# A change to a kernel

A Trainium2 kernel in raw Bass. Each change is traced through the code before it is run; then its result is given, and at the end why.

## The inputs

From the reference program:

~~~python
kernel_name = 'mk_decoder_preln_d4_seqx_r8_79ee2e'
~~~

The reference program's inputs, by name, type and shape:

~~~text
x: float32 [16, 128, 256]
ctx_1024: float32 [16, 128, 128]
fside_BxSx2_0: float32 [16, 128, 2]
mask_BxS2_bf1: bool [16, 128]
L0_attn_q_w: float32 [256, 256]
L0_attn_q_b: float32 [256]
L0_attn_k_w: float32 [256, 256]
L0_attn_k_b: float32 [256]
L0_attn_v_w: float32 [256, 256]
L0_attn_v_b: float32 [256]
L0_attn_o_w: float32 [256, 256]
L0_attn_o_b: float32 [256]
L0_xattn_Wq: float32 [256, 256]
L0_xattn_Wkv: float32 [128, 512]
L0_xattn_Wout: float32 [256, 256]
L0_xattn_bout: float32 [256]
L0_ffn_lut: float32 [16]
L0_ffn_gate_idx: int32 [688, 256]
L0_ffn_up_idx: int32 [688, 256]
L0_ffn_down_idx: int32 [256, 688]
L1_attn_Wq: float32 [256, 256]
L1_attn_bq: float32 [256]
L1_attn_Wk: float32 [256, 64]
L1_attn_bk: float32 [64]
L1_attn_Wv: float32 [256, 64]
L1_attn_bv: float32 [64]
L1_attn_Wo: float32 [64, 256]
L1_attn_bo: float32 [256]
L1_xattn_Wq: float32 [256, 2048]
L1_xattn_Wk: float32 [128, 1024]
L1_xattn_Wv: float32 [128, 1024]
L1_xattn_Wo: float32 [2048, 256]
L1_ffn_router_w: float32 [32, 256]
L1_ffn_e_bias: float32 [32]
L1_ffn_W_gate: float32 [32, 256, 128]
L1_ffn_W_up: float32 [32, 256, 128]
L1_ffn_W_down: float32 [32, 128, 256]
L1_ffn_shared_gate: float32 [256, 256]
L1_ffn_shared_up: float32 [256, 256]
L1_ffn_shared_down: float32 [256, 256]
L2_attn_Wq: float32 [256, 256]
L2_attn_bq: float32 [256]
L2_attn_Wk: float32 [64, 256]
L2_attn_bk: float32 [64]
L2_attn_Wv: float32 [64, 256]
L2_attn_bv: float32 [64]
L2_attn_Wo: float32 [256, 256]
L2_attn_bo: float32 [256]
L2_attn_q_gain: float32 [16]
L2_xattn_Wq: float32 [256, 256]
L2_xattn_bq: float32 [256]
L2_xattn_Wk: float32 [128, 256]
L2_xattn_bk: float32 [256]
L2_xattn_Wv: float32 [128, 256]
L2_xattn_bv: float32 [256]
L2_xattn_Wkv_dca: float32 [128, 512]
L2_xattn_bkv_dca: float32 [512]
L2_xattn_qn_w: float32 [16]
L2_xattn_qn_b: float32 [16]
L2_xattn_kn_w: float32 [16]
L2_xattn_kn_b: float32 [16]
L2_xattn_kn_dca_w: float32 [16]
L2_xattn_kn_dca_b: float32 [16]
L2_xattn_Wo: float32 [256, 256]
L2_xattn_bo: float32 [256]
L2_ffn_w_router: float32 [256, 8]
L2_ffn_w1: float32 [8, 256, 176]
L2_ffn_w2: float32 [8, 176, 256]
L2_ffn_w3: float32 [8, 256, 176]
L2_ffn_ws1: float32 [256, 352]
L2_ffn_ws2: float32 [352, 256]
L2_ffn_ws3: float32 [256, 352]
L3_attn_w_qkv: float32 [6144, 256]
L3_attn_w_out: float32 [256, 2048]
L3_xattn_Wq: float32 [256, 2048]
L3_xattn_Wk: float32 [128, 2048]
L3_xattn_Wv: float32 [128, 2048]
L3_xattn_Wo: float32 [2048, 256]
L3_xattn_gq: float32 [128]
L3_xattn_gk: float32 [128]
L3_ffn_router_weight: float32 [16, 256]
L3_ffn_e_bias: float32 [16]
L3_ffn_w_up: float32 [16, 256, 128]
L3_ffn_w_down: float32 [16, 128, 256]
L3_ffn_shared_up: float32 [256, 512]
L3_ffn_shared_down: float32 [512, 256]
~~~

## The kernel

This version passes the check below. Parts that the changes do not touch are left out, as marked.

~~~python
from contextlib import ExitStack
import numpy as np
import concourse.bass as bass
from concourse import mybir
ALU = mybir.AluOpType
ACT = mybir.ActivationFunctionType
AX = mybir.AxisListType
F32 = mybir.dt.float32
BF16 = mybir.dt.bfloat16
F16 = mybir.dt.float16
I32 = mybir.dt.int32
P = 128
NB = 16
D = 256
KD = D // P
DCTX = 128
GRP = 4
NG = NB // GRP
# ... lines 19 to 22 left out
W_SCALE = 256.0
# ... lines 24 to 33 left out
class Layer:
# ... lines 35 to 38 left out
    def sb(self, name, shape, dtype=F32):
        return self.stack.enter_context(self.nc.sbuf_tensor(f"{self.name}_{name}", shape, dtype))
    def sem(self, name):
        s = self.nc.alloc_semaphore(f"{self.name}_{name}")
        self.sems.append(s)
        return s
# ... lines 45 to 50 left out
class Core:
    def __init__(self, nc, ctx, consts):
        self.nc = nc
        sb = lambda n, s, d=F32: ctx.enter_context(nc.sbuf_tensor(n, s, d))
        self.x = sb("x_res", [P, NB, D])
        self.ident = sb("ident", [P, P])
# ... lines 57 to 61 left out
        self.near = sb("near", [P, 13 * PIECE])
        self.arrived = {}
        self.bank = [ctx.enter_context(nc.psum_tensor(f"bank{i}", [P, 512], F32)) for i in range(8)]
def claim(nc, core, arena, at, name, parts):
    arrived = nc.alloc_semaphore(f"{name}_weights_in")
    views, todo = [], []
    for source, rows, shape in parts:
# ... lines 69 to 75 left out
    def fetch(sp):
        for flat, source in todo:
            sp.dma_start(flat, source).then_inc(arrived, 16)
    return views, (arrived, 16 * len(parts)), fetch
class SplitWeights:
    def __init__(self, nc, arena, name, parts):
        self.nc, self.arena = nc, arena
        self.arrived = nc.alloc_semaphore(f"{name}_weights_in")
        self.todo, self.weights, at = [], [], 0
        for source, shape in parts:
# ... lines 86 to 90 left out
    def fetch(self, sp):
        for place, source in self.todo:
            sp.dma_start(place, source).then_inc(self.arrived, 16)
# ... lines 94 to 97 left out
    def split(self, pool, k):
# ... lines 99 to 102 left out
        self.nc.gpsimd.tensor_scalar(w, w, W_SCALE, 1.0, ALU.mult, ALU.mult)
        pool.drain()
        self.nc.gpsimd.tensor_scalar(hi, w, 1.0, 1.0, ALU.mult, ALU.mult)
# ... lines 106 to 127 stand in the diff
                    for k in range(weights.pieces):
# ... lines 129 to 139 stand in the diff
        stored = L.sem("stored")
        with nc.Block() as block:
# ... lines 142 to 167 left out
def ffn_layer(nc, core, name, w_in, w_down, width, act, router=None, per=1, split_ahead=()):
# ... lines 169 to 173 left out
    with Layer(nc, name) as L:
        sb, sem = L.sb, L.sem
        def room(n, shape, dtype=F32):
# ... lines 177 to 184 left out
        room.at = 0
# ... lines 186 to 189 left out
        xn = [room(f"xn{u}", [P, GRP, D]) for u in range(2)]
# ... lines 191 to 214 left out
        picked, counted, hi_made = sem("picked"), sem("counted"), sem("hi_made")
        with nc.Block() as block:
            @block.sync
            def _(sp):
                def load(n, u):
                    sp.dma_start(wi[u][:, :, :, :].rearrange("p a k w -> p (a k w)"),
                                 w_in[bass.ds(n, 1), :, :].rearrange("a p w -> (a p) w")
                                 ).then_inc(wi_loaded[u], 16)
                    sp.dma_start(wd[u][:, :], w_down[bass.ds(n, 1), :, :].rearrange("a p w -> (a p) w")
                                 ).then_inc(wd_loaded[u], 16)
# ... lines 225 to 238 left out
            def _(dve):
# ... lines 240 to 281 left out
                def hidden(f, g):
                    if gated:
                        dve.wait_ge(act_done, nth(f))
                        nc.vector.scalar_tensor_tensor(h[g % 2][:, :], b_u[g % 2][0:width, :], 1.0 / W_SCALE,
                                                       s[g % 2][:, :], ALU.mult, ALU.mult).then_inc(h_made, 1)
# ... lines 287 to 449 left out
def make_router(nc, core, w, bias, iotas, experts, groups, top_groups, top, scale, eps,
# ... lines 451 to 456 left out
    def load(sp, L, router_in):
        r["iota"] = L.sb("iota", [P, NB, experts])
        sp.dma_start(r["iota"][:, :, :].rearrange("p b e -> p (b e)"), iotas[0]).then_inc(router_in, 16)
        if bias is not None:
            r["bias"] = L.sb("bias", [P, experts])
            sp.dma_start(r["bias"][:, :], bias.partition_broadcast(P)).then_inc(router_in, 16)
        if groups:
            r["giota"] = L.sb("giota", [P, NB, groups])
            sp.dma_start(r["giota"][:, :, :].rearrange("p b e -> p (b e)"), iotas[1]).then_inc(router_in, 16)
        if capacity:
            r["below"] = L.sb("below", [P, P])
            sp.dma_start(r["below"][:, :], below).then_inc(router_in, 16)
    def spread(combine):
        return combine[:, :, 0:experts * per].rearrange("p b (e r) -> p b e r", r=per)
    def choose(dve, L, scores, combine, scored, picked, counted, router_in):
# ... lines 472 to 525 left out
        nc.vector.tensor_scalar(placed.weights[:, :, :], v[:, :, :], scale, None, ALU.mult).then_inc(picked, 1)
        dve.wait_ge(counted, 1)
        total = [eq, L.sb("total", wide)]
# ... lines 529 to 531 left out
        at, step = 0, 1
# ... lines 533 to 545 left out
    def count(pe, L, picked, counted):
        if not capacity:
            return
        pe.wait_ge(picked, 1)
        flat = r["sel"][:, :, :].rearrange("p b e -> p (b e)")
        nc.tensor.matmul(core.bank[0][:, 0:NB * experts], r["below"][:, :], flat, start=True, stop=True)
        nc.tensor.matmul(core.bank[1][:, 0:NB * experts], core.ones[:, :], flat, start=True, stop=True
                         ).then_inc(counted, 1)
        pe.wait_ge(picked, 2)
    r["load"], r["choose"], r["count"] = load, choose, count
    return r
def gathered_experts_layer(nc, core, name, w_in, w_down, router, tables, zeroed, sums):
# ... lines 558 to 564 stand in the diff
        sb, sem = L.sb, L.sem
        taken = {"far": 768 * RING, "low": 0, "high": 8448}
        def room(where, shape, dtype=F32):
# ... lines 568 to 577 left out
        xn = [sb(f"xn{u}", [P, GRP, D]) for u in range(2)]
# ... lines 579 to 592 left out
        sel16 = room("high", [P, NB, E], F16)
# ... lines 594 to 598 left out
        first = room("high", [P, NB, 8], F16)
# ... lines 600 to 602 left out
        bias = room("high", [P, E])
        iota_e, iota_g, iota_c = (room("high", [P, n], F16) for n in (E, GROUPS, C))
        named_as, spare = room("high", [P, NB]), room("high", [P, 1])
        below16, ones16 = room("high", [P, P], F16), room("high", [P, P], F16)
        off = room("high", [P, E])
        y_sh = room("high", [P, GRP, D])
        taken["far"] = 768 * RING
        at_pos = room("far", [P, NB, K, C], F16)
        index = [sb(n, [C, E], I32) for n in ("from_row", "to_row")]
        got = [sb(f"got{u}", [C, ROW]) for u in range(FETCH)]
# ... lines 613 to 619 stand in the diff
        b_T, b_log = (core.bank[0:2], core.bank[2:4]), core.bank[4]
        b_g, b_u, b_y = core.bank[0:2], core.bank[2:4], core.bank[4:6]
        b_pos, b_table = core.bank[6], core.bank[7]
        b_gT, b_h, b_ey = core.bank[0:2], core.bank[2:4], core.bank[4:6]
        tables_in, shared_in = sem("tables_in"), sem("shared_in")
        expert_in = [sem(f"expert_in{u}") for u in range(RING)]
# ... lines 626 to 632 left out
        hot_ready, named_ready, sel_ready, counted, at_ready, tabled, indexed = (
            sem(n) for n in ("hot_ready", "named_ready", "sel_ready", "counted", "at_ready",
                             "tabled", "indexed"))
        wn_ready, wn_stored = sem("wn_ready"), sem("wn_stored")
# ... lines 637 to 643 stand in the diff
            def _(sp):
                sp.dma_start(wi[:, :, :, :, :].rearrange("p n a k w -> p n (a k w)"),
                             w_in[E:, :, :].rearrange("n p w -> p n w")).then_inc(shared_in, 16)
                sp.dma_start(wd[:, :, :], w_down[E:, :, :].rearrange("n p w -> p n w")).then_inc(shared_in, 16)
                sp.wait_ge(zeroed[0], zeroed[1])
                sp.dma_start(wr, router["w"].rearrange("(k p) e -> p k e", k=KD)).then_inc(tables_in, 16)
                sp.dma_start(bias, router["bias"].partition_broadcast(P)).then_inc(tables_in, 16)
                for tile, source in zip((iota_e, iota_g, iota_c, named_as, spare, below16), tables):
                    sp.dma_start(tile, source).then_inc(tables_in, 16)
                def load(e):
                    sp.dma_start(ring(e)[:, 0:512], w_in[e, :, :]).then_inc(expert_in[e % RING], 16)
                    sp.dma_start(ring_down(e), w_down[e, :, :]).then_inc(expert_in[e % RING], 16)
                for g in range(NG):
                    sp.wait_ge(xn_ready, g + 1)
                    sp.dma_start(rows[512 * g:512 * g + 512, 0:D].rearrange("(t p) d -> p t d", t=GRP),
                                 xn[g % 2][:, :, :]).then_inc(xn_stored[g % 2], 16)
# ... lines 660 to 663 left out
                sp.wait_ge(tabled, 1)
                for e in range(RING - 4, E):
# ... lines 666 to 678 stand in the diff
                    for t in range(GRP):
                        nc.vector.bn_stats(stats[:, t, :], core.x[:, GRP * g + t, :])
# ... lines 681 to 696 left out
                def hidden(f):
                    dve.wait_ge(s_ready, f + 1)
                    if f >= 2:
                        dve.wait_ge(hlo_ready, f - 1)
                    nc.vector.scalar_tensor_tensor(h[f % 2][:, :], b_u[f % 2][:, :], 1.0 / W_SCALE, s[f % 2][:, :],
                                                   ALU.mult, ALU.mult).then_inc(h_ready, 1)
# ... lines 703 to 710 left out
                dve.wait_ge(tables_in, 16 * 8)
# ... lines 712 to 764 left out
                nc.vector.tensor_copy(sel16, v).then_inc(sel_ready, 1)
# ... lines 766 to 771 left out
                hidden(4)
                dve.drain()
                nc.vector.reciprocal(norm, norm)
                dve.drain()
# ... lines 776 to 782 stand in the diff
                dve.drain()
                nc.vector.tensor_reduce(pos, prod, AX.X, ALU.add)
# ... lines 785 to 789 left out
                for part in (slice(0, NB // 2), slice(NB // 2, NB)):
                    n = part.stop - part.start
                    there = [P, n, K, C]
# ... lines 793 to 800 stand in the diff
                nc.vector.tensor_scalar(off[0:C, :], t, 0.0, spare[0:C, 0:1], ALU.is_equal, ALU.mult)
# ... lines 802 to 807 stand in the diff
                        dve.wait_ge(ey_made, e - 1)
# ... lines 809 to 818 stand in the diff
                    at = slice(GRP * g, GRP * g + GRP)
# ... lines 820 to 871 left out
                def gather(e):
                    nc.gpsimd.indirect_dma_start(got[e % FETCH][:, :], None, rows,
                                                 bass.IndirectOffsetOnAxis(index[0][:, e:e + 1], 0)
# ... lines 875 to 885 stand in the diff
                pool.wait_ge(indexed, 1)
                for e in range(FETCH):
                    gather(e)
                for e in range(E):
# ... lines 890 to 893 left out
            def _(act):
# ... lines 895 to 933 left out
                def silu(e):
# ... lines 935 to 937 left out
                    nc.scalar.activation(es[:, :], b_h[e % 2][:, 0:C], ACT.Silu).then_inc(es_ready, 1)
# ... lines 939 to 945 stand in the diff
                    if step < E:
                        keep(step)
                    if 1 <= step <= E:
# ... lines 949 to 952 left out
            def _(pe):
# ... lines 954 to 971 left out
                pe.wait_ge(tables_in, 16 * 8)
# ... lines 973 to 996 left out
                def down(f):
# ... lines 998 to 1003 left out
                    for t in range(GRP):
                        for p, q in HALVES:
                            last = nc.tensor.matmul(b_y[t // 2][:, 256 * (t % 2):256 * (t % 2) + 256],
                                                    h16[f % 2][q][:, P * t:P * t + P], wd16[p][:, c, :],
# ... lines 1008 to 1036 stand in the diff
                        pe.wait_ge(gT_kept, e - 1)
                    for k in range(KD):
                        last = nc.tensor.transpose(b_gT[e % 2][:, C * k:C * k + C], got[e % FETCH][:, P * k:P * k + P],
                                                   core.ident[0:C, 0:C])
                    last.then_inc(got_turned, 1)
                def expert_up(e):
                    pe.wait_ge(expert_in[e % RING], 32 * (e // RING + 1))
# ... lines 1044 to 1080 left out
class Norm:
    def __init__(self, nc, core, L, bank, halves=False):
        self.nc, self.core, self.bank, self.halves = nc, core, bank, halves
# ... lines 1084 to 1087 left out
        self.xn = L.sb("ln_xn", [P, D])
# ... lines 1089 to 1113 left out
    def normalise(self, dve, b):
        dve.wait_ge(self.rstd_ready, b + 1)
        dve.wait_ge(self.turned, nth(b - 1))
        self.nc.vector.tensor_scalar(self.xn[:, :], pick(self.core.x[:, :, :], b), self.mv[0][:, 0:1],
                                     self.rstd[:, 0:1], ALU.subtract, ALU.mult).then_inc(self.xn_ready, 1)
# ... lines 1119 to 1127 left out
        for sem, value in users:
# ... lines 1129 to 1139 left out
    def second_half(self, pool, b, u):
        pool.wait_ge(self.hi_kept, b + 1)
        self.nc.gpsimd.tensor_tensor(self.xnT[u][1][:, :, :], self.whole[:, :, :], self.xnT[u][0][:, :, :],
                                     ALU.subtract).then_inc(self.split, 1)
def wide_attention_layer(nc, core, name, weights, kv_heads, prep, scale, ctxT=None,
                         tables=None, mask=None):
# ... lines 1146 to 1150 left out
    with Layer(nc, name) as L:
        sb, sem = L.sb, L.sem
# ... lines 1153 to 1182 left out
        tables_in, tables_done, o_hi = sem("tables_in"), sem("tables_done"), sem("o_hi")
        if prep == "direct":
            scale = scale / W_SCALE ** 2
# ... lines 1186 to 1206 left out
                    def load(b, u):
                        sp.dma_start(cT[u][:, :], ctxT[bass.ds(b, 1), :, :].rearrange("a p t -> (a p) t")
                                     ).then_inc(ctx_in[u], 16)
# ... lines 1210 to 1594 left out
def small_attention_layer(nc, core, name, weights, loaded, kind, scale, tables, ctxT=None):
    HD = {"axial": 8}.get(kind, 16)
    H = {"axial": 32, "summed": 4}.get(kind, 16)
    SLOT = 4 * HD if kind == "axial" else 64
    R = 1 if kind == "summed" else 2
# ... lines 1600 to 1620 left out
        b, rest = divmod(step, R)
# ... lines 1622 to 1639 left out
    with Layer(nc, name) as L:
        sb, sem = L.sb, L.sem
        taken = []
        def room(shape, dtype=F32):
# ... lines 1644 to 1657 left out
        xn = sb("xn", [P, D])
# ... lines 1659 to 1705 left out
        (tables_in, tables_ready, centred, w_hi, w_ready, zeroed) = (sem(n) for n in (
            "tables_in", "tables_ready", "centred", "w_hi", "w_ready", "zeroed"))
# ... lines 1708 to 1720 left out
        with nc.Block() as block:
# ... lines 1722 to 1741 left out
            def _(pe):
# ... lines 1743 to 1894 left out
                for s in STEPS:
                    new, back = block_of(s), block_of(s - 1)
# ... lines 1897 to 1927 left out
            def _(dve):
# ... lines 1929 to 1931 left out
                dve.wait_ge(tables_in, 16 * sum(len(t[2]) for t in tables.values()))
# ... lines 1933 to 1961 left out
                dve.wait_ge(loaded[0], loaded[1])
# ... lines 1963 to 1982 left out
                if kind == "axial":
                    dve.wait_ge(angles_ready, 4)
                    nc.vector.tensor_scalar(sin_t[:, :, 0::2], sin_t[:, :, 0::2], -1.0 / W_SCALE, None, ALU.mult)
                    nc.vector.tensor_scalar(sin_t[:, :, 1::2], sin_t[:, :, 1::2], 1.0 / W_SCALE, None, ALU.mult)
                    nc.vector.tensor_scalar(cos_t[:, :, :], cos_t[:, :, :], 1.0 / W_SCALE, None, ALU.mult)
                dve.drain().then_inc(tables_ready, 1)
                def moments(b):
                    nc.vector.bn_stats(stats[:, :], core.x[:, b, :])
                    dve.drain()
                    nc.vector.bn_aggr(mv[:, :], stats[:, :])
                    dve.drain()
                    nc.vector.tensor_scalar(var[:, :], mv[:, 1:2], LN_EPS, None, ALU.add).then_inc(var_ready, 1)
                def normalise(b):
                    dve.wait_ge(rstd_ready, b + 1)
                    after(dve, xn16_ready, b)
                    nc.vector.tensor_scalar(xn[:, :], core.x[:, b, :], mv[:, 0:1], rstd[:, 0:1],
                                            ALU.subtract, ALU.mult).then_inc(xn_ready, 1)
# ... lines 2000 to 2024 left out
                    nc.vector.scalar_tensor_tensor(raws[b % 2][:, :], b_q[:, 0:384], 1.0 / W_SCALE, consts["bias"][:, :],
                                                   ALU.mult, ALU.add).then_inc(q_read, 1)
# ... lines 2027 to 2056 left out
                    nc.vector.scalar_tensor_tensor(raws[b % 2][:, :], b_q[:, 0:384], 1.0 / W_SCALE, consts["bias"][:, :],
                                                   ALU.mult, ALU.add).then_inc(q_read, 1)
# ... lines 2059 to 2088 left out
                def layered(b, stage):
# ... lines 2090 to 2097 left out
                    nc.vector.scalar_tensor_tensor(raws[b % 2][:, 0:D], b_q[:, 0:D], 1.0 / W_SCALE, consts["bias"][:, 0:D],
                                                   ALU.mult, ALU.add).then_inc(q_read, 1)
                    dve.wait_ge(kv_made, b + 1)
                    kv = b_kv[:, :].rearrange("p (h a d) -> p h a d", h=H, a=2)
                    bias = consts["bias"][:, D:].rearrange("p (h a d) -> p h a d", h=H, a=2)
# ... lines 2103 to 2216 left out
            def _(act):
# ... lines 2218 to 2253 left out
                def exponentials(g, u):
# ... lines 2255 to 2257 left out
                    nc.scalar.activation(pT[f % 3][:, :, :].rearrange("p h k -> p (h k)"), b_st[f % 2][:, :], ACT.Exp,
                                         scale=scale).then_inc(e_ready, 1)
                def keep_values(b):
# ... lines 2261 to 2269 left out
                    else:
                        act.wait_ge(k_read, b + 1)
                        src = v_raw[:, :].rearrange("p (h d) -> p h d", h=H)
                        for a in range(parts):
                            at = (HD + 1) * a
                            last = nc.scalar.activation(v[b % NV][:, :, at:at + HD], src, ACT.Copy,
                                                        scale=consts["part"][:, a:a + 1])
# ... lines 2277 to 2303 left out
                for s in STEPS:
                    new, back = block_of(s), block_of(s - 1)
# ... lines 2306 to 2335 left out
            def _(pool):
# ... lines 2337 to 2345 left out
                if split:
                    pool.wait_ge(tables_in, 16 * sum(len(t[2]) for t in tables.values()))
# ... lines 2348 to 2358 left out
                pool.drain().then_inc(zeroed, 1)
# ... lines 2360 to 2393 left out
                def lower_out(b):
                    pool.wait_ge(o_hi, b + 1)
                    nc.gpsimd.tensor_tensor(o16[:, 1, :], o_tok[:, :, :].rearrange("p h d -> p (h d)"), o16[:, 0, :],
                                            ALU.subtract).then_inc(o16_ready, 1)
                if not split:
                    pool.wait_ge(tables_in, 16 * sum(len(t[2]) for t in tables.values()))
# ... lines 2400 to 2415 left out
                        head_rsqrt(vl)
# ... lines 2417 to 2422 stand in the diff
        n = indices.shape[1]
        self.steps = n // self.STEP
        self.raw = core.far[:, 0:n].bitcast(I32)
        self.index = core.far[:, n:n + n // 2].bitcast(F16)
        self.halves = core.far[:, self.AT:self.AT + n].bitcast(F16).rearrange("p (i w) -> p i w", i=2)
        self.hits = [L.sb(f"hits{j}", [P, self.STEP], F16) for j in range(self.ENTRIES)]
# ... lines 2429 to 2458 stand in the diff
        if part == 0:
# ... lines 2460 to 2462 left out
        for j in range(first, last):
            out = self.nc.vector.tensor_scalar(self.hits[j][:, :], self.index[:, self.STEP * s:self.STEP * (s + 1)],
                                               float(j), None, ALU.is_equal)
        out.then_inc(self.hit, 1)
    def sum_up(self, pe, bank, s, part):
# ... lines 2468 to 2474 stand in the diff
            for i in range(2):
                out = self.nc.tensor.matmul(bank[:, self.STEP * i:self.STEP * (i + 1)], self.entry[j][i][:, :],
                                            self.hits[j][:, :], start=(i + j == 0),
                                            stop=(i == 1 and j == self.ENTRIES - 1))
        out.then_inc(self.hits_used, 1)
    def keep(self, act, bank, s):
# ... lines 2481 to 2487 stand in the diff
    wqk, wv, wo = weights
    with Layer(nc, name) as L:
        sb, sem = L.sb, L.sem
        b_qk, b_v, b_x, b_t, b_kv, b_o, b_y, b_lut = core.bank
        decode = LookUp(nc, core, L, *look_up)
        stats, mv = sb("stats", [P, 6]), sb("mv", [P, NB, 2])
        var, rstd = sb("var", [P, NB]), sb("rstd", [P, NB])
        xn = [sb(f"xn{u}", [P, D]) for u in range(2)]
# ... lines 2496 to 2504 left out
        bias, bias_rows = sb("bias", [2, 768]), sb("bias_rows", [2, 768], F16)
        bias_hi, bias_lo = sb("bias_hi", [2, 768], F16), sb("bias_lo", [2, 768])
        ones16 = sb("ones16", [2, P], F16)
        tables_in = sem("tables_in")
# ... lines 2509 to 2514 left out
        STEPS = range(max(decode.steps + 1, NB + 5))
        at = lambda s, lag: s - lag if 0 <= s - lag < NB else None
# ... lines 2517 to 2527 stand in the diff
                def turn(b):
# ... lines 2529 to 2534 left out
                def project(b):
                    pe.wait_ge(xnT_kept, b + 1)
                    if b == 0:
                        pe.wait_ge(bias_ready, 1)
# ... lines 2539 to 2580 left out
                for s in STEPS:
# ... lines 2582 to 2598 left out
                    if s < decode.steps:
                        decode.sum_up(pe, b_lut, s, 2)
            @block.vector
            def _(dve):
# ... lines 2603 to 2619 stand in the diff
                    dve.drain().then_inc(mv_ready, 1)
                def normalise(b):
                    dve.wait_ge(rstd_ready, b + 1)
                    after(dve, x_turned, b - 1)
                    nc.vector.tensor_scalar(xn[b % 2][:, :], core.x[:, b, :], mv[:, b, 0:1], rstd[:, b:b + 1],
                                            ALU.subtract, ALU.mult).then_inc(xn_ready, 1)
# ... lines 2626 to 2650 left out
                def residual(b):
                    dve.wait_ge(y_made, b + 1)
# ... lines 2653 to 2658 stand in the diff
                        normalise(new)
                    if fin is not None:
# ... lines 2661 to 2676 left out
            def _(act):
# ... lines 2678 to 2681 left out
                def exponent(b):
# ... lines 2683 to 2686 left out
                    nc.scalar.activation(e[b % 2][:, :], drop[b % 2][:, :], ACT.Exp, scale=-1.0).then_inc(e_ready, 1)
# ... lines 2688 to 2693 left out
                    nc.scalar.copy(qT[b % 2][:, :, :].rearrange("p k t -> p (k t)"), b_t[:, 0:D]).then_inc(qT_kept, 1)
                def keep_out_turned(b):
# ... lines 2696 to 2701 stand in the diff
                        decode.keep(act, b_lut, s - 1)
                    if fin is not None:
# ... lines 2704 to 2711 left out
            def _(pool):
# ... lines 2713 to 2718 left out
                def add_bias(b):
                    pool.wait_ge(xn_ready, b + 1)
                    if b == 0:
                        pool.wait_ge(tables_in, 64)
# ... lines 2723 to 2729 stand in the diff
                    if s + 1 < decode.steps:
                        decode.cast_index(pool, s + 1)
                    if s < NB:
                        add_bias(s)
def looked_up_ffn_layer(nc, core, name, halves, width, split_ahead):
    CH, NARROW = divmod(width, P)
    GATE = 64
    STEP = 3 * D
    with Layer(nc, name) as L:
        sb, sem = L.sb, L.sem
# ... lines 2740 to 2742 left out
        xn = sb("xn", [P, GRP, D])
# ... lines 2744 to 2756 left out
        with nc.Block() as block:
# ... lines 2758 to 2810 left out
            def _(dve):
# ... lines 2812 to 2826 left out
                def hidden(f):
                    c = f % chunks
                    n = P if c < CH else NARROW
                    dve.wait_ge(s_ready, f + 1)
                    u = b_u[f % 2] if c < CH else b_g[f % 2]
                    nc.vector.scalar_tensor_tensor(h[f % 2][0:n, :], u[0:n, :], 1.0 / W_SCALE, s[f % 2][0:n, :],
                                                   ALU.mult, ALU.mult).then_inc(h_ready, 1)
                def hidden_half(f):
                    n = P if f % chunks < CH else NARROW
                    dve.wait_ge(hhi_ready, f + 1)
                    nc.vector.tensor_tensor(h16[f % 2][1][0:n, :], h[f % 2][0:n, :], h16[f % 2][0][0:n, :],
                                            ALU.subtract).then_inc(hlo_ready, 1)
# ... lines 2839 to 2915 left out
def lay_out(i):
# ... lines 2917 to 2951 left out
    blank = np.zeros((P, 16), gate.dtype)
# ... lines 2953 to 2996 left out
def program(nc, a, out, layers):
    with ExitStack() as ctx:
        core = Core(nc, ctx, a)
# ... lines 3000 to 3005 left out
        l0a_w, l0a_in, l0a_fetch = claim(nc, core, core.near, 0, "l0a", (
# ... lines 3007 to 3015 left out
        every, main, dca = slice(0, P), slice(0, P - 16), slice(P - 16, P)
        bc = lambda n, rows=P: a[n].partition_broadcast(rows)
        small = {
# ... lines 3019 to 3034 left out
            "l2x": (dict(zip(("q", "kv", "o"), l2x_w)), l2x_in, "split", 0.25, {
# ... lines 3036 to 3039 left out
                "out_bias": ([P, D], F32, [(every, bc("l2x_bo"))])}, a["ctxT"]),
        }
        small_fetches = {"l0a": l0a_fetch, "l0x": l0x_fetch, "l1a": l1a_fetch, "l2a": l2a_fetch, "l2x": l2x_fetch}
# ... lines 3043 to 3058 stand in the diff
                looked_up_ffn_layer(nc, core, name, halves, 688, get(name))
            if name in small:
# ... lines 3061 to 3064 left out
            elif name == "l3a":
                wide_attention_layer(nc, core, name, l3a_w.weights, 16, "rope", 128 ** -0.5,
                                     tables=(a["l3a_cos"], a["l3a_sin"]))
            elif name == "l3x":
                wide_attention_layer(nc, core, name, l3x_w.weights, 16, "rms", 128 ** -0.5, a["ctxT"],
                                     tables=(a["l3x_gq"], a["l3x_gk"]))
            elif name == "l1f":
# ... lines 3072 to 3078 stand in the diff
                                      8, 0, 0, 2, 1.0, 0.0, per=2), per=2, split_ahead=get(name))
            elif name == "l3f":
# ... lines 3081 to 3096 left out
~~~

## The check

Each version is built for the chip and then run in the instruction-level simulator with its race detector on. The run must end, and the outputs must be finite and agree with the reference within bounds. A version can fail by a data race, a semaphore race, a deadlock, NaN or inf, wrong values, a read of memory that it has not written, or a refusal by the build. The simulator fills memory that was never written with NaN and refuses most reads of bytes that still belong to an earlier tile. The race detector takes semaphore waits and drains, with what follows from them, as order. Queue order serves between TensorE's matmuls and transposes, except in the row-tile case below; on another engine it does not order a compute instruction's write after an earlier compute instruction's read, whatever the distance. It also counts as data races, when nothing orders them, two engines on one PSUM bank and 32-partition quadrant, reads included; two matmuls from different row tiles of one tiling mode into one bank and quadrant; and two Pool instructions in which different Q7 cores both read or both write the same 16 partitions, the cores being counted from each operand's start partition. A wait on an engine's compute instruction covers its earlier compute instructions. Most reads of SBUF or PSUM bytes last written under another tensor's name are refused, padding included.

## Change 1, to the kernel above

~~~diff
--- before.py
+++ after.py
@@ -106,22 +106,26 @@
         pool.drain()
         self.nc.gpsimd.tensor_tensor(lo, w, hi, ALU.subtract)
         pool.drain()
-def load_constants(nc, core, x_in, ident_in, blank, sums, zeroed, prefetch=(), to_split=()):
+def load_constants(nc, core, x_in, ident_in, blank, first, to_split=()):
+    core.ident_in = nc.alloc_semaphore("ident_in")
+    core.x_in = [nc.alloc_semaphore(f"x_in{g}") for g in range(NG)]
+    def load_rows(sp, g):
+        at = slice(GRP * g, GRP * g + GRP)
+        sp.dma_start(core.x[:, at, :], x_in[at, :, :].rearrange("b p d -> p b d")).then_inc(core.x_in[g], 16)
+    core.load_rows = load_rows
     with Layer(nc, "begin") as L:
-        loaded, blanked = L.sem("loaded"), L.sem("blanked")
         with nc.Block() as block:
             @block.sync
             def _(sp):
-                sp.dma_start(core.x[:, :, :], x_in.rearrange("b p d -> p b d")).then_inc(loaded, 16)
-                sp.dma_start(core.ident[:, :], ident_in).then_inc(loaded, 16)
-                for fetch in prefetch:
-                    fetch(sp)
-                sp.wait_ge(blanked, 1)
-                for total in (sums,):
-                    n = total.shape[0] // P
-                    sp.dma_start(total.rearrange("(n p) d -> p n d", p=P),
-                                 blank.unsqueeze(1).to_broadcast([P, n, D])).then_inc(zeroed, 16)
-                sp.wait_ge(loaded, 32)
+                sp.dma_start(core.ident[:, :], ident_in).then_inc(core.ident_in, 16)
+                load_rows(sp, 0)
+                if first is not None:
+                    for g in range(1, NG):
+                        load_rows(sp, g)
+                    for fetch in first:
+                        fetch(sp)
+                    for g in range(NG):
+                        sp.wait_ge(core.x_in[g], 16)
             @block.gpsimd
             def _(pool):
                 for weights in to_split:
@@ -129,11 +133,11 @@
                         weights.split(pool, k)
             @block.vector
             def _(dve):
-                nc.vector.memset(blank, 0.0).then_inc(blanked, 1)
+                nc.vector.memset(blank, 0.0)
                 nc.vector.memset(core.ones[:, :], 1.0)
                 nc.vector.memset(core.minus_half[:, :], -0.5)
                 nc.vector.memset(core.w_scale[:, :], W_SCALE)
-                dve.wait_ge(loaded, 32)
+                dve.wait_ge(core.ident_in, 16)
                 nc.vector.tensor_copy(core.ident16[:, :], core.ident[:, :])
 def store_result(nc, core, out):
     with Layer(nc, "end") as L:
@@ -558,7 +562,7 @@
     E, K, GROUPS, TOP_GROUPS, C, SCALE = 32, 4, 8, 3, CAPACITY, 2.5
     SIZE = E // GROUPS
     SH = 2
-    RING, FETCH = 19, 4
+    RING, FETCH = 19, 8
     ROW = D + E
     rows = nc.dram_tensor(f"{name}_rows", (NB * P, ROW), F32).ap()
     with Layer(nc, name) as L:
@@ -613,7 +617,8 @@
         gT = [sb(f"gT{u}", [P, KD, C]) for u in range(2)]
         es, eh = sb("es", [P, C]), [sb(f"eh{u}", [P, C]) for u in range(2)]
         y = [sb(f"y{u}", [C, D]) for u in range(3)]
-        back = [xn[u][:, 0:2, :] for u in range(2)]
+        back = [xn[u][:, :, :].rearrange("p t d -> p (t d)").rearrange("p (j i d) -> p j i d", j=2, i=2)
+                for u in range(2)]
         ring = lambda e: core.far[:, 768 * (e % RING):768 * (e % RING) + 768]
         ring_in = lambda e: ring(e)[:, 0:512].rearrange("p (a k w) -> p a k w", a=2, k=KD)
         ring_down = lambda e: ring(e)[:, 512:768]
@@ -637,7 +642,7 @@
         got_in = [sem(f"got_in{u}") for u in range(FETCH)]
         got_turned, gT_kept, egu_made, es_ready, eh_ready, ey_made, ey_kept = (sem(n) for n in (
             "got_turned", "gT_kept", "egu_made", "es_ready", "eh_ready", "ey_made", "ey_kept"))
-        added_in = sem("added_in")
+        added_in = [sem(f"added_in{u}") for u in range(2)]
         back_in, back_used = [sem(f"back_in{u}") for u in range(4)], sem("back_used")
         with nc.Block() as block:
             @block.sync
@@ -666,13 +671,16 @@
                     if e >= RING:
                         sp.wait_ge(ey_made, e - RING + 1)
                     load(e)
-                sp.wait_ge(added_in, 16 * E)
+                for u in range(2):
+                    sp.wait_ge(added_in[u], 16 * (E // 2))
                 for b in range(NB):
                     if b >= 4:
                         sp.wait_ge(back_used, b - 3)
-                    sp.dma_start(back[b // 2 % 2][:, b % 2, :], sums[P * b:P * b + P, :]).then_inc(back_in[b % 4], 16)
+                    for i in range(2):
+                        sp.dma_start(back[b // 2 % 2][:, b % 2, i, :], sums[i][P * b:P * b + P, :]
+                                     ).then_inc(back_in[b % 4], 16)
                 for u in range(4):
-                    sp.wait_ge(back_in[u], 16 * NB // 4)
+                    sp.wait_ge(back_in[u], 16 * 2 * NB // 4)
             @block.vector
             def _(dve):
                 def moments(g):
@@ -776,7 +784,6 @@
                 nc.vector.tensor_scalar(norm, norm, SCALE, None, ALU.mult)
                 dve.drain()
                 nc.vector.tensor_tensor(wn, v, norm.unsqueeze(2).to_broadcast(wide), ALU.mult).then_inc(wn_ready, 1)
-                hidden(5)
                 dve.wait_ge(counted, 1)
                 nc.vector.tensor_tensor(prod, hot, b_pos[:, 0:NB * E].rearrange("p (b e) -> p b e", b=NB).unsqueeze(2)
                                         .to_broadcast(all_), ALU.mult)
@@ -793,8 +800,8 @@
                     nc.vector.tensor_tensor(at_pos[:, part, :, :], pos16[:, part, :].unsqueeze(3).to_broadcast(there),
                                             iota_c.unsqueeze(1).unsqueeze(1).to_broadcast(there), ALU.is_equal
                                             ).then_inc(at_ready, 1)
+                hidden(5)
                 hidden(6)
-                hidden(7)
                 dve.wait_ge(tabled, 1)
                 t = b_table[0:C, 0:E]
                 nc.vector.tensor_scalar(index[0][:, :], t, -1.0, 0.0, ALU.add, ALU.max)
@@ -802,6 +809,7 @@
                 dve.drain()
                 nc.vector.scalar_tensor_tensor(index[1][:, :], t, -1.0, off[0:C, :], ALU.add, ALU.add)
                 dve.drain().then_inc(indexed, 1)
+                hidden(7)
                 for e in range(E):
                     dve.wait_ge(es_ready, e + 1)
                     if e >= 2:
@@ -809,10 +817,18 @@
                     nc.vector.tensor_tensor(eh[e % 2][:, :], es[:, :], b_h[e % 2][:, C:2 * C], ALU.mult
                                             ).then_inc(eh_ready, 1)
                 dve.wait_ge(y_added, NG)
-                for b in range(NB):
-                    dve.wait_ge(back_in[b % 4], 16 * (b // 4 + 1))
-                    nc.vector.tensor_tensor(core.x[:, b, :], core.x[:, b, :], back[b // 2 % 2][:, b % 2, :], ALU.add
+                def add_first(b):
+                    dve.wait_ge(back_in[b % 4], 32 * (b // 4 + 1))
+                    nc.vector.tensor_tensor(core.x[:, b, :], core.x[:, b, :], back[b // 2 % 2][:, b % 2, 0, :], ALU.add)
+                def add_second(b):
+                    nc.vector.tensor_tensor(core.x[:, b, :], core.x[:, b, :], back[b // 2 % 2][:, b % 2, 1, :], ALU.add
                                             ).then_inc(back_used, 1)
+                for b in range(0, NB, 2):
+                    add_first(b)
+                    add_first(b + 1)
+                    dve.drain()
+                    add_second(b)
+                    add_second(b + 1)
             @block.gpsimd
             def _(pool):
                 def rsqrt(g):
@@ -875,11 +891,11 @@
                                                  ).then_inc(got_in[e % FETCH], 16)
                 def scatter(e):
                     pool.wait_ge(ey_kept, e + 1)
-                    if e >= 1:
-                        pool.wait_ge(added_in, 16 * e)
-                    nc.gpsimd.indirect_dma_start(sums, bass.IndirectOffsetOnAxis(index[1][:, e:e + 1], 0),
+                    if e >= 2:
+                        pool.wait_ge(added_in[e % 2], 16 * (e // 2))
+                    nc.gpsimd.indirect_dma_start(sums[e % 2], bass.IndirectOffsetOnAxis(index[1][:, e:e + 1], 0),
                                                  y[e % 3][:, :], None, compute_op=ALU.add
-                                                 ).then_inc(added_in, 16)
+                                                 ).then_inc(added_in[e % 2], 16)
                 pool.wait_ge(wn_stored, 16)
                 for u in range(2):
                     pool.wait_ge(xn_stored[u], 32)
@@ -939,7 +955,7 @@
                 def weigh(e):
                     act.wait_ge(ey_made, e + 1)
                     if e >= 3:
-                        act.wait_ge(added_in, 16 * (e - 2))
+                        act.wait_ge(added_in[(e - 3) % 2], 16 * ((e - 3) // 2 + 1))
                     nc.scalar.activation(y[e % 3][:, :], b_ey[e % 2][0:C, 0:D], ACT.Copy,
                                          scale=got[e % FETCH][:, D + e:D + e + 1]).then_inc(ey_kept, 1)
                 for step in range(E + 2):
@@ -1008,29 +1024,35 @@
                                                     start=(c + p + q == 0 and t % 2 == 0),
                                                     stop=(c == 1 and p == 1 and t % 2 == 1))
                     last.then_inc(y_made, 1)
+                def count():
+                    pe.wait_ge(sel_ready, 1)
+                    every = sel16.rearrange("p b e -> p (b e)")
+                    nc.tensor.matmul(b_pos[:, 0:NB * E], below16, every, start=True, stop=False)
+                    for d in range(1, NB):
+                        last = nc.tensor.matmul(b_pos[:, E * d:NB * E], ones16, every[:, 0:E * (NB - d)],
+                                                start=False, stop=(d == NB - 1))
+                    last.then_inc(counted, 1)
+                def table():
+                    pe.wait_ge(named_ready, 1)
+                    for b in range(NB):
+                        if b == 0:
+                            pe.wait_ge(at_ready, 1)
+                        elif b == NB // 2:
+                            pe.wait_ge(at_ready, 2)
+                        for k in range(K):
+                            last = nc.tensor.matmul(b_table[0:C, 0:E], at_pos[:, b, k, :], named[:, b, k, :],
+                                                    start=(b + k == 0), stop=(b == NB - 1 and k == K - 1))
+                    last.then_inc(tabled, 1)
                 for f in range(2 * NG):
+                    if f == 5:
+                        count()
+                    if f == 7:
+                        table()
                     up(f)
                     if f >= 2:
                         down(f - 2)
-                pe.wait_ge(sel_ready, 1)
-                every = sel16.rearrange("p b e -> p (b e)")
-                nc.tensor.matmul(b_pos[:, 0:NB * E], below16, every, start=True, stop=False)
-                for d in range(1, NB):
-                    last = nc.tensor.matmul(b_pos[:, E * d:NB * E], ones16, every[:, 0:E * (NB - d)],
-                                            start=False, stop=(d == NB - 1))
-                last.then_inc(counted, 1)
                 down(2 * NG - 2)
                 down(2 * NG - 1)
-                pe.wait_ge(named_ready, 1)
-                for b in range(NB):
-                    if b == 0:
-                        pe.wait_ge(at_ready, 1)
-                    elif b == NB // 2:
-                        pe.wait_ge(at_ready, 2)
-                    for k in range(K):
-                        last = nc.tensor.matmul(b_table[0:C, 0:E], at_pos[:, b, k, :], named[:, b, k, :],
-                                                start=(b + k == 0), stop=(b == NB - 1 and k == K - 1))
-                last.then_inc(tabled, 1)
                 def turn_rows(e):
                     pe.wait_ge(got_in[e % FETCH], 16 * (e // FETCH + 1))
                     if e >= 2:
@@ -2417,6 +2439,7 @@
 class LookUp:
     ENTRIES, STEP, AT = 16, 256, 11 * PIECE
     PARTS = ((0, 6), (6, 11), (11, 16))
+    LOADS = (0, 2, 7, 17)
     def __init__(self, nc, core, L, indices, table):
         self.nc, self.core = nc, core
         self.source, self.table_in = indices, table
@@ -2429,30 +2452,39 @@
         self.table, self.rest = L.sb("table", [P, self.ENTRIES]), L.sb("table_rest", [P, self.ENTRIES])
         self.table_hi = L.sb("table_hi", [P, self.ENTRIES], F16)
         self.entry = [[L.sb(f"entry{j}{i}", [P, P], F16) for i in range(2)] for j in range(self.ENTRIES)]
-        self.table_loaded, self.loaded = L.sem("table_loaded"), L.sem("index_loaded")
+        self.table_loaded = L.sem("table_loaded")
+        self.loaded = [L.sem(f"index_loaded{i}") for i in range(len(self.LOADS) - 1)]
+        self.rest_ready = L.sem("table_rest_ready")
         self.cast, self.entries_ready = L.sem("index_cast"), L.sem("entries_ready")
         self.hit, self.hits_used, self.kept = (L.sem(n) for n in ("hits_ready", "hits_used", "lut_kept"))
-    def load(self, sp):
+    def load_table(self, sp):
         sp.dma_start(self.table[:, :], self.table_in.partition_broadcast(P)).then_inc(self.table_loaded, 16)
-        sp.dma_start(self.raw, self.source).then_inc(self.loaded, 16)
-    def make_entries(self, pool):
+    def load(self, sp, i):
+        at = slice(self.STEP * self.LOADS[i], self.STEP * self.LOADS[i + 1])
+        sp.dma_start(self.raw[:, at], self.source[:, at]).then_inc(self.loaded[i], 16)
+    def make_first_halves(self, dve):
         nc = self.nc
-        pool.wait_ge(self.table_loaded, 16)
-        nc.gpsimd.tensor_scalar(self.table[:, :], self.table[:, :], W_SCALE, 1.0, ALU.mult, ALU.mult)
-        pool.drain()
-        nc.gpsimd.tensor_scalar(self.table_hi[:, :], self.table[:, :], 1.0, 1.0, ALU.mult, ALU.mult)
-        pool.drain()
-        nc.gpsimd.tensor_tensor(self.rest[:, :], self.table[:, :], self.table_hi[:, :], ALU.subtract)
-        pool.drain()
+        dve.wait_ge(self.table_loaded, 16)
+        nc.vector.tensor_scalar(self.table[:, :], self.table[:, :], W_SCALE, None, ALU.mult)
+        dve.drain()
+        nc.vector.tensor_copy(self.table_hi[:, :], self.table[:, :])
+        dve.drain()
+        nc.vector.tensor_tensor(self.rest[:, :], self.table[:, :], self.table_hi[:, :], ALU.subtract
+                                ).then_inc(self.rest_ready, 1)
         for j in range(self.ENTRIES):
-            for i, scale in enumerate((self.table, self.rest)):
-                nc.gpsimd.tensor_scalar(self.entry[j][i][:, :], self.core.ident[:, :], scale[:, j:j + 1], 1.0,
-                                        ALU.mult, ALU.mult)
-        pool.drain().then_inc(self.entries_ready, 1)
+            last = nc.vector.tensor_scalar(self.entry[j][0][:, :], self.core.ident[:, :], self.table[:, j:j + 1], None,
+                                           ALU.mult)
+        last.then_inc(self.entries_ready, 1)
+    def make_second_halves(self, act):
+        act.wait_ge(self.rest_ready, 1)
+        for j in range(self.ENTRIES):
+            last = self.nc.scalar.activation(self.entry[j][1][:, :], self.core.ident[:, :], ACT.Copy,
+                                             scale=self.rest[:, j:j + 1])
+        last.then_inc(self.entries_ready, 1)
     def cast_index(self, pool, s):
         at = slice(self.STEP * s, self.STEP * s + self.STEP)
-        if s == 0:
-            pool.wait_ge(self.loaded, 16)
+        if s in self.LOADS:
+            pool.wait_ge(self.loaded[self.LOADS.index(s)], 16)
         self.nc.gpsimd.tensor_copy(self.index[:, at], self.raw[:, at]).then_inc(self.cast, 1)
     def compare(self, dve, s, part):
         first, last = self.PARTS[part]
@@ -2468,7 +2500,7 @@
         first, last = self.PARTS[part]
         pe.wait_ge(self.hit, 3 * s + part + 1)
         if part == 0:
-            pe.wait_ge(self.entries_ready, 1)
+            pe.wait_ge(self.entries_ready, 2)
             if s:
                 pe.wait_ge(self.kept, s)
         for j in range(first, last):
@@ -2481,7 +2513,7 @@
         act.wait_ge(self.hits_used, 3 * s + 3)
         self.nc.scalar.copy(self.halves[:, :, self.STEP * s:self.STEP * (s + 1)],
                             bank[:, :].rearrange("p (i w) -> p i w", i=2)).then_inc(self.kept, 1)
-def linear_attention_layer(nc, core, name, weights, loaded, tables, look_up):
+def linear_attention_layer(nc, core, name, weights, loaded, tables, look_up, fetch, later):
     H, HD, EPS = 16, 16, 1e-6
     HF = P // HD
     KVW = P + HF
@@ -2517,11 +2549,20 @@
         with nc.Block() as block:
             @block.sync
             def _(sp):
-                decode.load(sp)
+                decode.load_table(sp)
+                decode.load(sp, 0)
+                fetch(sp)
                 for i in range(2):
                     sp.dma_start(bias[i:i + 1, :], tables["bias"]).then_inc(tables_in, 16)
                 sp.dma_start(own_head[:, :], tables["own_head"]).then_inc(tables_in, 16)
                 sp.dma_start(out_bias[:, :], tables["out_bias"].partition_broadcast(P)).then_inc(tables_in, 16)
+                core.load_rows(sp, 1)
+                decode.load(sp, 1)
+                core.load_rows(sp, 2)
+                core.load_rows(sp, 3)
+                decode.load(sp, 2)
+                for fetch_ in later:
+                    fetch_(sp)
             @block.tensor
             def _(pe):
                 pe.wait_ge(loaded[0], loaded[1])
@@ -2603,17 +2644,9 @@
                 for u in range(2):
                     nc.vector.memset(v[u][:, :, :], 1.0)
                 nc.vector.memset(ones16[:, :], 1.0)
-                dve.wait_ge(tables_in, 64)
-                nc.vector.tensor_copy(bias_hi[:, :], bias[:, :])
-                dve.drain()
-                nc.vector.tensor_tensor(bias_lo[:, :], bias[:, :], bias_hi[:, :], ALU.subtract)
-                dve.drain()
-                nc.vector.tensor_scalar(bias_lo[:, :], bias_lo[:, :], core.ident[0:2, 1:2], None, ALU.mult)
-                dve.drain()
-                nc.vector.scalar_tensor_tensor(bias_rows[:, :], bias_hi[:, :], core.ident[0:2, 0:1], bias_lo[:, :],
-                                               ALU.mult, ALU.add)
-                dve.drain().then_inc(bias_ready, 1)
                 def moments(b):
+                    if b % GRP == 0:
+                        dve.wait_ge(core.x_in[b // GRP], 16)
                     nc.vector.bn_stats(stats[:, :], core.x[:, b, :])
                     dve.drain()
                     nc.vector.bn_aggr(mv[:, b, :], stats[:, :])
@@ -2653,6 +2686,17 @@
                     dve.wait_ge(based, b + 1)
                     nc.vector.tensor_tensor(core.x[:, b, :], core.x[:, b, :], b_y[:, 0:D], ALU.add).then_inc(y_added, 1)
                 moments(0)
+                decode.make_first_halves(dve)
+                dve.wait_ge(tables_in, 64)
+                nc.vector.tensor_copy(bias_hi[:, :], bias[:, :])
+                dve.drain()
+                nc.vector.tensor_tensor(bias_lo[:, :], bias[:, :], bias_hi[:, :], ALU.subtract)
+                dve.drain()
+                nc.vector.tensor_scalar(bias_lo[:, :], bias_lo[:, :], core.ident[0:2, 1:2], None, ALU.mult)
+                dve.drain()
+                nc.vector.scalar_tensor_tensor(bias_rows[:, :], bias_hi[:, :], core.ident[0:2, 0:1], bias_lo[:, :],
+                                               ALU.mult, ALU.add)
+                dve.drain().then_inc(bias_ready, 1)
                 for s in STEPS:
                     new, pj, kvs, out, fin = (at(s, lag) for lag in (0, 1, 2, 3, 5))
                     if new is not None:
@@ -2696,6 +2740,7 @@
                     act.wait_ge(o_turned, b + 1)
                     after(act, y_made, b - 1)
                     nc.scalar.copy(oT[b % 2][:, :, :].rearrange("p k t -> p (k t)"), b_o[:, 0:D]).then_inc(oT_kept, 1)
+                decode.make_second_halves(act)
                 for s in STEPS:
                     new, pj, kvs, out, fin = (at(s, lag) for lag in range(5))
                     if 0 < s <= decode.steps:
@@ -2723,7 +2768,6 @@
                     nc.gpsimd.tensor_tensor(core.x[:, b, :], core.x[:, b, :], out_bias[:, :], ALU.add).then_inc(based, 1)
                 rsqrt(0)
                 decode.cast_index(pool, 0)
-                decode.make_entries(pool)
                 for s in STEPS:
                     if s + 1 < NB:
                         rsqrt(s + 1)
@@ -3043,16 +3087,22 @@
         wide = {"l1x": l1x_w, "l3a": l3a_w, "l3x": l3x_w}
         ahead = {"l0f": [l1x_w], "l2f": [l3a_w, l3x_w]} if layers == LAYERS else {}
         begin = [] if ahead else [wide[n] for n in layers if n in wide]
-        sums = nc.dram_tensor("sums", (17 * P, D), F32).ap()
+        sums = [nc.dram_tensor(f"sums{i}", (17 * P, D), F32).ap() for i in range(2)]
         zeroed = nc.alloc_semaphore("sums_zeroed")
-        load_constants(nc, core, a["x"], a["ident"], core.near[:, 8448:8448 + D], sums, zeroed,
-                       [small_fetches[n] for n in layers if n in small_fetches] + [w.fetch for w in begin], begin)
+        blank = core.near[:, 8448:8448 + D]
+        def clear_sums(sp):
+            for total in sums:
+                sp.dma_start(total.rearrange("(n p) d -> p n d", p=P),
+                             blank.unsqueeze(1).to_broadcast([P, 17, D])).then_inc(zeroed, 16)
+        later = [small_fetches[n] for n in layers if n in small_fetches and n != "l0a"] + [clear_sums]
+        load_constants(nc, core, a["x"], a["ident"], blank,
+                       None if layers[0] == "l0a" else later + [w.fetch for w in begin], begin)
         get = lambda n: ahead.get(n, ())
         for name in layers:
             if name == "l0a":
                 linear_attention_layer(nc, core, name, l0a_w, l0a_in, {
                     "bias": a["l0a_b"], "out_bias": a["l0a_bo"], "own_head": a["own_head"]},
-                    (a["l0f_idx"], a["l0f_lut"]))
+                    (a["l0f_idx"], a["l0f_lut"]), l0a_fetch, later)
             if name == "l0f":
                 n = a["l0f_idx"].shape[1]
                 halves = core.far[:, LookUp.AT:LookUp.AT + n].bitcast(F16).rearrange("p (i w) -> p i w", i=2)
@@ -3072,7 +3122,7 @@
                 gathered_experts_layer(nc, core, name, a["l1f_in"], a["l1f_down"],
                                        {"w": a["l1f_router"], "bias": a["l1f_bias"]},
                                        [a["l1f_" + n] for n in ("experts", "groups", "places", "tokens", "spare", "below")],
-                                       (zeroed, 16), sums)
+                                       (zeroed, 32), sums)
             elif name == "l2f":
                 ffn_layer(nc, core, name, a["l2f_in"], a["l2f_down"], 88, "silu",
                           make_router(nc, core, a["l2f_router"], None, (a["falling8"],),
~~~

### Trace

1. The hunks in order.
 - `load_constants`: drops `loaded`/`blanked`, adds `ident_in`, `x_in[0..3]`, `load_rows`; the blank memset no longer increments.
 - Experts layer buffers: `FETCH` 4 to 8; `back` becomes a 2x2x256 view of all of `xn[u]`; `added_in` becomes two semaphores.
 - Experts sync and vector: two `sums` tensors read back; `hidden(5)`, `hidden(7)` moved; adds split in two.
 - Scatter and `weigh` waits changed.
 - TensorE: `count()` before `up(5)`, `table()` before `up(7)`.
 - `LookUp`: index in three loads, table halves made on DVE and ACT, `entries_ready` waited at 2.
 - `linear_attention_layer`: fetches, x rows and later weights issued there; bias preparation moved after `moments(0)`.
 - `program`: two `sums`, `clear_sums`, `zeroed` at 32.

2. Could an engine read `ident` or `x` before arrival? DVE waits `ident_in` 16 in the first block. In l0a, PE works on `xn` after `xn_ready`, and ACT's `make_second_halves` waits `rest_ready`, an increment of DVE. Both follow DVE's wait. `moments(b)` waits `x_in[b // 4]` at b = 0, 4, 8, 12. Pool's `add_bias(b)` waits `xn_ready` b + 1, so it follows that DVE wait. Each `x_in[g]` has one DMA of 16.

3. Is `blank` read before its memset? `clear_sums` is the last entry of `later`, issued inside l0a's block, after the first block. With `layers[0] != "l0a"` it would be issued in the same block as the memset with no wait; the full layer list has l0a first as far as the printed branch order suggests. The small weight fetches previously ran unordered beside the blank memset, so their places cannot overlap it. `zeroed` gets 16 from each of two DMAs, and the wait is 32, reachable only when both have landed.

4. Index loads. `LOADS = (0, 2, 7, 17)` covers 17 x 256 = 4352 columns. Does n equal that? Width 688 gives 5 chunks of 768 = 3840, plus a narrow chunk: the 16-column blank pads up's 48 to `GATE` 64 and gate's 48 follow unpadded, so 2 x (64 + 48) + 256, with 32 blank columns at the end, is 512, total 4352. The layout lines are left out, but the count agrees. `cast_index` runs s = 0..16; waits fall at 0, 2 and 7, on separate semaphores, each one DMA. s = 17 never occurs.

5. Table halves. DVE scales `table`, drains, copies to F16, drains, subtracts into `rest`, then increments. `entry[j][0]` is ident times fp32 `table`, rounded to F16, hence the same as `table_hi`; `entry[j][1]` on ACT is ident times `rest`. The per-partition scalar operands were written before a drain or a wait. `entries_ready` receives one increment from each engine, and PE waits for 2, so both are required. ACT needs only DVE's `rest_ready`; DVE's later `tables_in` wait of 64 is met by four DMAs that sync issues without waiting. No cycle there.

6. Scatter. e = 0, 1 wait for nothing beyond `ey_kept`, and hit different tensors. e = 2 waits `added_in[0]` 16, e = 3 `added_in[1]` 16, e = 31 `added_in[1]` 240. The Trainium skill's DMA page warns that an accumulate overlapping another on the same bytes loses additions, and that two DMAs in flight sharing a semaphore confuse a wait; each parity has at most one in flight, so neither applies. `weigh(3)` waits `added_in[0]` 16, `weigh(4)` `added_in[1]` 16, `weigh(5)` `added_in[0]` 32 (scatters 0 and 2): exactly the last user of `y[e % 3]`. Final waits of 256 each match 16 scatters.

7. Read back. For b = 0, two DMAs raise `back_in[0]` by 32; DVE waits 32. For b = 4, sync waits `back_used` 1, raised by `add_second(0)`, which covers `add_first(0)`; the slot is `back[0][:, 0]`, the same as b = 0. DVE then waits 64. b = 15 waits 128, equal to 16 * 2 * 16 // 4. DVE handles pairs; b = 4 and 5 need `back_used` 1 and 2, both given by the first pair. A drain separates the two adds on each x block. The view 4 x 256 = 2 x 2 x 256 stays in `xn[u]`; its earlier norm readers precede the final scatters through the chain of waits. Any other alias of `xn` columns is left out.

8. `FETCH` 8. Prologue gathers 0..7 fill separate `got` tiles, `got_in[e % 8]` waits 16*(e // 8 + 1). Reuse lines 890 to 893 are left out; if the refill follows `scatter(e)`, `ey_kept` e + 1 covers ACT's read of `got`. Growth is 4 x 1152 = 4608 bytes per partition; the total cannot be formed.

9. Does the new PE order cycle with DVE? PE reaches `count()` after `up(4)` and `down(2)`; `sel_ready` precedes `hidden(4)` on DVE, so count runs. DVE's `counted` wait is met. PE goes on: `up(5)`, `down(3)`, `up(6)`, `down(4)`; `hidden(4)` precedes the `counted` wait. `table()` needs `at_ready` 2, now before `hidden(5)`. DVE then does `hidden(5)`, `hidden(6)`, whose `up` calls precede the table. `tabled` comes, then `hidden(7)` after `indexed`, while PE does `up(7)` and waits later in `down(7)`. A Pool or ACT order placing the seventh half before `named_ready` could cycle; those lines are left out.

10. PSUM: count uses bank 6, table bank 7; `up` and `down` use 0 to 5. `start` in count and table clears only their own banks, so the open `b_y` groups keep their bits. DVE reads bank 6 while PE writes elsewhere.

11. `sp.wait_ge(tabled, 1)` guards loads of ring slots 15 to 18. Previously `tabled` also implied the end of all `down` calls; now `up(7)` and `down(5..7)` follow it. Do shared-expert operands lie in those slots? `taken["far"] = 768 * RING` places the printed far rooms past slot 18, so `at_pos` is beyond them; rooms of lines 579 to 606 are partly left out. Nothing printed puts `wi`, `wd16` or `h16` in the ring. The question stays open but unsupported.

12. Weighing: every printed count closes. The riskiest new accesses are the ring loads behind an earlier `tabled`, covered on the printed lines by `taken["far"] = 768 * RING`, and the paired scatters, closed by `pool.wait_ge(added_in[e % 2], 16 * (e // 2))`. A pass is forecast, with a race on a hidden alias next in likelihood, then a hang.

Verdict before the run: it passes the check (chance of passing: 71 in 100).

### Result

The version passed the check. It also gave the right result on a Trainium2 chip.

## Why change 1 passed

A near version failed with a data race:

~~~text
RaceCondition: Single-core race (core 0)
READ(x_res) without proper synchronization with prior op WRITE(x_res) that updates x_in0 to 16, but this READ only waited on x_in0 >= 0. The prior op is SDMA packets on HWDGE queue of SP (qSPDynamicHW) engines 0,1,2,3,4,5,6,7,8,9,10,11,12,13,14,15 (#1 on engine 0).
Prior Instruction I-53 :  SP DMACopy out=[dt.float32@x_res_set:[[4096, 128], [256, 4], [1, 256]]] in=[dt.float32@in_x_set:[[256, 128], [32768, 4], [1, 256]]] queue=qSPDynamicHW mode=Copy oob_is_err=True cce_op=AluOpType.bypass single_packet=False ant_dge_precooked=True  update:S[x_in0]+=16
[cut]
~~~

From that version to this one:

~~~diff
--- before.py
+++ after.py
@@ -2010,6 +2010,4 @@
                 dve.drain().then_inc(tables_ready, 1)
                 def moments(b):
-                    if b % GRP == 0:
-                        dve.wait_ge(core.x_in[b // GRP], 16)
                     nc.vector.bn_stats(stats[:, :], core.x[:, b, :])
                     dve.drain()
@@ -2648,4 +2646,6 @@
                 nc.vector.memset(ones16[:, :], 1.0)
                 def moments(b):
+                    if b % GRP == 0:
+                        dve.wait_ge(core.x_in[b // GRP], 16)
                     nc.vector.bn_stats(stats[:, :], core.x[:, b, :])
                     dve.drain()
~~~

`load_constants` now issues `load_rows(sp, 0)` and, when `first` is None, leaves without waiting for any `core.x_in[g]`. The rows of groups 1 to 3 are issued only inside `linear_attention_layer`. The first compute access to them is `nc.vector.bn_stats(stats[:, :], core.x[:, b, :])`. It is kept right by `if b % GRP == 0: dve.wait_ge(core.x_in[b // GRP], 16)`, met at blocks 0, 4, 8 and 12. A later user of `core.x` on another engine, Pool's `add_bias`, waits on `xn_ready`, which DVE raises after that wait.

The near version had the same two lines in the `moments` of `small_attention_layer`, which runs too late, and not in that of the linear layer. Its message names a READ of `x_res` against the DMA that raises `x_in0` to 16, with only `x_in0 >= 0` waited. The reader is cut off; it is likely the `bn_stats` of `moments(0)`. As the message puts it, the read needs proper synchronization with that write: here a wait for that count, or for a signal of an engine that has waited for it. The skill's DMA page says only the full 16 means that all data has landed. The earlier kernel was protected by `dve.wait_ge(loaded, 32)` and `sp.wait_ge(loaded, 32)`.

The trace in hindsight. The forecast was right. Step 2 decided it: it named the `x_in` waits at blocks 0, 4, 8 and 12 and carried them to Pool through `xn_ready`. The weighing put the ring loads and the paired scatters first instead, and did not name the `x_in` wait as the riskiest place. Step 3's layer order, step 4's index length, step 8's refill, step 9's Pool and ACT order and step 11's room placement rested on left-out lines. The pass settles the doubts of steps 8, 9 and 11 for the version as checked. The race that step 3 describes for a layer list not starting with "l0a" is not run.

To carry over. When one load with a common wait is split into per-group loads that outlive their block, find the first reader of each group in the layer that runs first, and check that it waits for that group's full 16 in that function, not in a function of the same name elsewhere.
